# A change to a kernel

A Trainium2 kernel in Tile for eight cores. Each change is traced through the code before it is run; then its result is given, and at the end why.

## The inputs

From the reference program:

~~~python
kernel_name = 'mk_adj_resnorm_d2_adj_r2_045291'
_drawn_inputs = setup_float32
def setup_float32(seed: int=0):
    np.random.seed(seed)
    _w = jnp.asarray
    def _rec_inputs():
        import jax
        import jax.numpy as jnp
        _gk = jax.random.key(0)
        x = -8.776e-05 + 1 * jax.random.normal(jax.random.fold_in(_gk, 1), (10000, 128), jnp.float32)
        _a = jax.random.bernoulli(jax.random.fold_in(_gk, 2), 0.0002, (10000, 10000))
        _a = jnp.logical_or(_a, jnp.eye(10000, dtype=bool))
        _af = _a.astype(jnp.float32)
        _af = _af * jax.random.uniform(jax.random.fold_in(_gk, 3), (10000, 10000), jnp.float32, 0.05, 1)
        adj = _af
        return (x, adj)
    x, adj = _rec_inputs()
    def _L0_gnn_setup():
        import jax, jax.numpy as jnp
        import numpy as np
        N_USER = 10000
        N_ITEM = 10000
        HID = 128
        key = jax.random.key(0)
        k1, k2, k3, k4, k5, k6, k7 = jax.random.split(key, 7)
        scale = 1.0 / np.sqrt(HID)
        return {'user_feat': jax.random.normal(k1, (N_USER, HID), dtype=jnp.float32), 'item_feat': jax.random.normal(k2, (N_ITEM, HID), dtype=jnp.float32), 'adj': jax.random.uniform(k3, (N_USER, N_ITEM), dtype=jnp.float32), 'W_item': jax.random.uniform(k4, (HID, HID), dtype=jnp.float32, minval=-scale, maxval=scale), 'b_item': jax.random.uniform(k5, (HID,), dtype=jnp.float32, minval=-scale, maxval=scale), 'W_user': jax.random.uniform(k6, (HID, HID), dtype=jnp.float32, minval=-scale, maxval=scale), 'b_user': jax.random.uniform(k7, (HID,), dtype=jnp.float32, minval=-scale, maxval=scale)}
    _L0_gnn_all = _L0_gnn_setup()
    _L0_gnn_in = {k: v for k, v in _L0_gnn_all.items() if k in ('item_feat', 'W_item', 'b_item', 'W_user', 'b_user')}
    del _L0_gnn_all
    def _L1_gnn_setup():
        import jax, jax.numpy as jnp
        import numpy as np
        N = 4096
        F_IN = 128
        F_OUT = 128
        key = jax.random.key(0)
        k1, k2, k3 = jax.random.split(key, 3)
        H = jax.random.normal(k1, (N, F_IN), dtype=jnp.float32)
        A_tilde = jax.random.uniform(k2, (N, N), dtype=jnp.float32)
        limit = np.sqrt(6.0 / (F_IN + F_OUT)).astype(np.float32)
        W = jax.random.uniform(k3, (F_IN, F_OUT), dtype=jnp.float32, minval=-limit, maxval=limit)
        return {'H': H, 'A_tilde': A_tilde, 'W': W}
    _L1_gnn_all = _L1_gnn_setup()
    _L1_gnn_in = {k: v for k, v in _L1_gnn_all.items() if k in ('W',)}
    del _L1_gnn_all
    return {'x': x, 'adj': adj, 'L0_gnn_item_feat': _L0_gnn_in['item_feat'], 'L0_gnn_W_item': _L0_gnn_in['W_item'], 'L0_gnn_b_item': _L0_gnn_in['b_item'], 'L0_gnn_W_user': _L0_gnn_in['W_user'], 'L0_gnn_b_user': _L0_gnn_in['b_user'], 'L1_gnn_W': _L1_gnn_in['W']}
def setup_float32(seed=0):
    import zlib
    import numpy as np
    out = dict(_drawn_inputs(seed))
    spreads = {}
    factors = {}
    for name, (base, spread) in spreads.items():
        noise = np.random.default_rng([zlib.crc32(name.encode()), seed]).standard_normal(out[name].shape)
        drawn = base * np.exp(spread * noise) if base else spread * noise
        out[name] = jnp.asarray(drawn.astype(out[name].dtype))
    for name, factor in factors.items():
        out[name] = (out[name] * factor).astype(out[name].dtype)
    return out
def setup_inputs():
    return {k: jnp.asarray(v).astype(jnp.bfloat16) for k, v in setup_float32(0).items()}
~~~

## The kernel

This version passes the check below.

~~~python
import heapq
import concourse.bass as bass
from concourse import mybir
from concourse.masks import make_identity
BF, F32, U32 = mybir.dt.bfloat16, mybir.dt.float32, mybir.dt.uint32
ACTF = mybir.ActivationFunctionType
ALU = mybir.AluOpType
NT = 10
SLOTS = 42
DEPTH = 3
GROUPS = [list(range(8))]
def input_shard_spec():
    rows = (("core_a", "core_b", "hbm"), None)
    return {"x": rows, "adj": rows}
ORDER = (9, 0, 1, 2, 3, 4, 5, 6, 7, 8)
RELOAD = ((9, 5), (0, 5))
TILES = ORDER + tuple(t for t, _ in RELOAD)
HALVED = (1, 2, 3)
def _plan(slots=SLOTS, t0=8.7, f_end=16.9, a1=24.7, dt=7.75, mm=0.0664, y_lag=7.2, dvt=0.605):
    mms = lambda p: 8 if p < 9 else 7
    seq = [(i, p, h) for i in range(NT) for h in ((1, 2) if i in HALVED else (0,)) for p in range(10)]
    for i, (t, first) in enumerate(RELOAD):
        seq += [(NT + i, p, 0) for p in ORDER[first:]]
    dropped = {(t, p) for t, first in RELOAD for p in ORDER[first:]}
    nload = NT + len(RELOAD)
    arr = [t0, a1, a1 + dt + 1.0] + [None] * (nload - 3)
    clock = {"pe": 0.0, "dve": 0.0}
    tdone, have, l1end, y = {}, {}, [None] * NT, [None] * NT
    nfree, freed = slots, []
    ti = 0
    l1 = [0, 0]
    tr_at, w_at, chain = {}, {}, {}
    done2, order = set(), []
    while len(done2) < 100:
        eng = "pe" if clock["pe"] <= clock["dve"] else "dve"
        now = clock[eng]
        cands = []
        if eng == "dve":
            for t, (k, at) in chain.items():
                cands.append((at, 0, ("c", t, k)))
            if ti < len(seq):
                i, p, h = seq[ti]
                if arr[i] is not None and (h == 2 or nfree > 0 or freed):
                    at = arr[i] - (dt / 2 if h == 1 else 0)
                    if h != 2 and nfree == 0:
                        at = max(at, freed[0])
                    cands.append((at, 1, ("T", i, p, h)))
        else:
            for t, at in tr_at.items():
                cands.append((at, 0, ("tr", t)))
            for t, at in w_at.items():
                cands.append((at, 0, ("w", t)))
            i, p = l1
            t = ORDER[i] if i < NT else None
            if (t, p) in tdone:
                f = 0 if i else t0 + (f_end - t0) * (p + 1) / 10 + 2.2
                cands.append((max(f, tdone[t, p]), 1, ("l1", t, p)))
            best = None
            for t in ORDER:
                if l1end[t] is None:
                    continue
                for p in ORDER:
                    if (t, p) not in done2 and y[p] is not None and (t, p) in have:
                        k = (max(y[p], have[t, p], now), 2, ("l2", t, p))
                        if best is None or k[0] < best[0]:
                            best = k
            if best:
                cands.append(best)
        live = [c for c in cands if c[0] <= now + 1e-6]
        if not live:
            other = clock["dve" if eng == "pe" else "pe"]
            clock[eng] = min([c[0] for c in cands] + [max(other, now) + 0.05])
            continue
        _, _, op = min(live, key=lambda c: (c[1], c[0]))
        order.append(op)
        kind, t = op[0], op[1]
        if kind == "T":
            i, p, h = op[1:]
            t = TILES[i]
            if h != 2:
                if nfree > 0:
                    nfree -= 1
                else:
                    heapq.heappop(freed)
            clock[eng] = now + (0.34 if h else 0.74 if t == 9 else dvt)
            if h != 1:
                tdone[t, p] = have[t, p] = clock[eng] + 0.1
                if p == 9 and i + 3 < nload:
                    arr[i + 3] = max(arr[i + 2] + dt + 0.73, clock[eng] + 1.8 + dt)
            ti += 1
        elif kind == "c":
            if op[2] == 0:
                clock[eng] = now + 0.73
                chain[t] = (1, now + 0.73 + 0.65)
            else:
                del chain[t]
                clock[eng] = now + 0.53
                y[t] = now + 0.53 + y_lag + (0.6 if t == ORDER[0] else 0)
        elif kind == "tr":
            del tr_at[t]
            clock[eng] = now + 0.07
            w_at[t] = now + 0.5
        elif kind == "w":
            del w_at[t]
            clock[eng] = now + 0.27
            chain[t] = (0, now + 0.27 + 0.35)
        elif kind == "l1":
            clock[eng] = now + mms(op[2]) * mm
            if op[1:] in dropped:
                del have[op[1:]]
                heapq.heappush(freed, clock[eng] + 0.2)
            l1[1] += 1
            if op[2] == 9:
                l1[:] = [l1[0] + 1, 0]
                l1end[t] = clock[eng]
                tr_at[t] = clock[eng] + 0.45
        else:
            clock[eng] = now + mms(op[2]) * mm
            done2.add(op[1:])
            heapq.heappush(freed, clock[eng] + 0.2)
    cutoff = next(i for i, op in enumerate(order) if op[0] == "l2" and op[2] == ORDER[-1])
    rest = [op for op in order[cutoff:] if op[0] == "l2"]
    assert len(rest) == len(order) - cutoff
    rem = {}
    for op in rest:
        rem.setdefault(op[1], []).append(op)
    tiles, mixed = sorted(rem, key=lambda t: (len(rem[t]), t)), []
    if NT - 1 in tiles[-3:]:
        tiles.remove(NT - 1)
        tiles.insert(NT - 4, NT - 1)
    for k, t in enumerate(tiles):
        due = round((k + 1) * (len(rest) - 4) / len(tiles))
        while len(mixed) + len(rem[t]) < due:
            fillers = [u for u in tiles[k + 1:] if len(rem[u]) > 1]
            if not fillers:
                break
            busy = tiles[k - 1] % 3 if k and mixed[-1][1] == tiles[k - 1] else -1
            filler = max(fillers, key=lambda u: (u % 3 != busy, len(rem[u])))
            mixed.append(rem[filler].pop(0))
        mixed += rem[t]
    return order[:cutoff] + mixed
def _kts(p):
    if p < 9:
        return [(2 * h + cc, par, 4 * h + 2 * cc + par, 38 * h + 4 * p + 2 * cc + par)
                for h in range(2) for cc in range(2) for par in range(2)]
    return [(0, 0, 0, 36), (0, 1, 1, 37), (1, 0, 2, 74), (1, 1, 3, 75), (2, 0, 4, 76), (2, 1, 5, 77)]
def kernel(tc, ins, outs):
    nc = tc.nc
    x, adj, feat = ins["x"], ins["adj"], ins["L0_gnn_item_feat"]
    out = outs[0]
    order = _plan()
    with (
        tc.sbuf_pool(name="const", bufs=1) as cp,
        tc.sbuf_pool(name="raw", bufs=3) as rp,
        tc.sbuf_pool(name="pieces", bufs=SLOTS) as pp,
        tc.sbuf_pool(name="small", bufs=3) as sp,
        tc.psum_pool(name="acc2", bufs=1) as ps2,
        tc.psum_pool(name="acc1", bufs=2) as ps1,
        tc.psum_pool(name="epi", bufs=1) as pse,
        tc.psum_pool(name="epo", bufs=2) as pso,
    ):
        ident = cp.tile([128, 128], BF, name="ident")
        make_identity(nc, ident[:])
        zero = cp.tile([128, 512], BF, name="zero")
        nc.vector.memset(zero[:], 0.0)
        eps = cp.tile([128, 1], F32, name="eps")
        nc.vector.memset(eps[:], 1e-5)
        warm = cp.tile([128, 1], F32, name="warm")
        nc.scalar.activation(out=warm[:], in_=eps[:], func=ACTF.Sqrt)
        one_row = cp.tile([1, 128], BF, name="one_row")
        nc.vector.memset(one_row[:], 1.0)
        b_rows = cp.tile([1, 2, 128], BF, name="b_rows")
        biases = cp.tile([128, 2, 128], BF, name="biases")
        wi_n = cp.tile([128, 128], BF, name="wi_n")
        wu_n = cp.tile([128, 128], BF, name="wu_n")
        w1 = cp.tile([128, 128], BF, name="w1")
        xs = cp.tile([128, NT, 128], BF, name="xs")
        def load_params():
            g = nc.gpsimd
            g.memset(fleft[:], 0.0)
            g.memset(xs[96:128, 9, :], 0.0)
            for dst, src in short_x_parts():
                g.dma_start(out=dst, in_=src)
            g.dma_start(out=fleft[0::8, 0:128],
                        in_=bass.AP(feat, 1248 * 128, [[1250 * 128, 8], [128, 2], [1, 128]]))
            g.dma_start(out=fleft[0::8, 128:129], in_=ones16[:])
            g.memset(feats[:, :, 128:129], 1.0)
            nc.scalar.dma_start(out=b_rows[:, 0, :], in_=bass.AP(ins["L0_gnn_b_item"], 0, [[0, 1], [1, 128]]))
            nc.scalar.dma_start(out=b_rows[:, 1, :], in_=bass.AP(ins["L0_gnn_b_user"], 0, [[0, 1], [1, 128]]))
            nc.scalar.dma_start(out=wi_n[:], in_=ins["L0_gnn_W_item"][:, :])
            nc.scalar.dma_start(out=wu_n[:], in_=ins["L0_gnn_W_user"][:, :])
        def x_parts(lo, hi):
            for s in range(8):
                h, q = divmod(s, 4)
                yield (xs[16 * s:16 * s + 16, lo:hi, :],
                       bass.AP(x, (38 * h + 4 * lo + q) * 128, [[76 * 128, 16], [4 * 128, hi - lo], [1, 128]]))
        def short_x_parts():
            for s in range(6):
                row, step = (38 * (s // 2) + 36 + s % 2, 76) if s < 4 else (1216 + s - 4, 2)
                yield xs[16 * s:16 * s + 16, 9, :], bass.AP(x, row * 128, [[step * 128, 16], [1, 128]])
            yield xs[96:98, 9, :], x[1248:1250, :]
        def late_parts():
            yield from x_parts(2, 4)
            yield from x_parts(4, 9)
            yield w1[:], ins["L1_gnn_W"][:, :]
        feats = cp.tile([128, 78, 129], BF, name="feats")
        fleft = cp.tile([128, 129], BF, name="fleft")
        yt = [cp.tile([128, 8 if t < 9 else 6, 128], BF, name=f"yt{t}") for t in range(NT)]
        yleft = cp.tile([128, 128], BF, name="yleft")
        nc.gpsimd.memset(yleft[:], 0.0)
        ones16 = cp.tile([16, 1], BF, name="ones16")
        nc.vector.memset(ones16[:], 1.0)
        def after(op, gate):
            tc.add_manual_dep(op.ins, gate.ins.name,
                              mybir.DependencyInfo(mybir.DependencyClass.Sync, mybir.DependencyReason.DATA),
                              reason="placed by hand")
        bulk, held = [], {}
        def bulk_load(out, in_):
            d = nc.sync.dma_start(out=out, in_=in_)
            size = out.shape[0] * out.shape[1]
            ahead = size
            for prev, n in reversed(bulk):
                ahead += n
                if ahead > DEPTH * 128 * 2500:
                    after(d, prev)
                    held["by"] = prev
                    break
            bulk.append((d, size))
            return d
        gates, late = {}, late_parts()
        def load(i):
            t = TILES[i]
            raw = rp.tile([128, 4, 2500], BF, name="raw")
            for q in range(4):
                if t < 9 or q < 2:
                    row, step = 4 * t + q, 38
                elif q == 2:
                    row, step = 1216, 1
                else:
                    nc.vector.memset(raw[:, 3, :].bitcast(U32), 0)
                    for a in range(4):
                        nc.gpsimd.dma_start(out=raw[32 * a:32 * a + 2, 3, :],
                                          in_=bass.AP(adj, 1248 * 10000 + 2500 * a, [[10000, 2], [1, 2500]]))
                    continue
                src = bass.AP(adj, row * 10000, [[2500, 4], [step * 10000, 32], [1, 2500]])
                gates[i, q] = bulk_load(raw[:, q, :], src)
                if i >= 2:
                    part = next(late, None)
                    if part is not None:
                        after(nc.sync.dma_start(out=part[0], in_=part[1]), held["by"])
            return raw
        def load_feats():
            st = rp.tile([128, 78, 128], BF, name="raw")
            later = []
            for n, (lo, hi) in enumerate(((0, 8), (38, 46), (8, 16), (46, 54), (16, 24), (54, 62),
                                          (24, 32), (62, 70), (32, 38), (70, 76))):
                src = bass.AP(feat, lo * 128, [[1250 * 128, 8], [76 * 128, 16], [1, (hi - lo) * 128]])
                bulk_load(st[:, lo:hi, :].rearrange("p s k -> p (s k)"), src)
                if n < 6:
                    nc.scalar.copy(out=feats[:, lo:hi, 0:128], in_=st[:, lo:hi, :])
                else:
                    later.append((lo, hi))
            src = bass.AP(feat, 1216 * 128, [[1250 * 128, 8], [2 * 128, 16], [1, 2 * 128]])
            nc.sync.dma_start(out=st[:, 76:78, :].rearrange("p s k -> p (s k)"), in_=src)
            later.append((76, 78))
            return [(feats[:, lo:hi, 0:128], st[:, lo:hi, :]) for lo, hi in later]
        pieces, lefts = {}, {}
        def transposes(t, p, raw, part):
            rw = raw[:].rearrange("p q n -> p (q n)").bitcast(U32)
            rq = rw.rearrange("p (qh x) -> p qh x", qh=8)
            body = rq[:, :, 0:608].rearrange("p qh (d hc cc) -> p hc cc qh d", d=16, hc=2)
            def put(dst, c, n, src):
                o = dst[:].rearrange("p c m two -> p (c m two)").bitcast(U32).rearrange("p (c m) -> p c m", m=128)[:, c:c + n]
                if t < 9:
                    lo, hi = ((0, 4), (0, 2), (2, 4))[part]
                    nc.vector.transpose(out=o.rearrange("p c (hb q d) -> p c q d hb", hb=2, q=4)[:, :, lo:hi],
                                        in_=src(2 * lo, 2 * hi))
                else:
                    nc.vector.transpose(out=o[:, :, 0:64].rearrange("p c (hb q d) -> p c q d hb", hb=2, q=2), in_=src(0, 4))
                    nc.vector.transpose(out=o[:, :, 64:96].rearrange("p c (hb d) -> p c d hb", hb=2), in_=src(4, 6))
                    nc.vector.transpose(out=o[:, :, 96:128], in_=src(6, 8))
            if part != 2:
                pieces[t, p] = pp.tile([128, 4, 128, 2], BF, name="pc")
            pc = pieces[t, p]
            if p < 9:
                put(pc, 0, 4, lambda a, b: body[:, :, 2 * p:2 * p + 2, a:b])
                return
            put(pc, 0, 2, lambda a, b: body[:, :, 18, a:b])
            put(pc, 2, 1, lambda a, b: rq[:, a:b, 608:624])
            if part != 1:
                lsrc = raw[:].rearrange("p q (h x) -> p (q h) x", h=2)[:, :, 1248:1250].unsqueeze(3).broadcast_to([128, 8, 2, 8])
                ldst = pc[:, 3, 0:64, :].rearrange("p a b -> p (a b)")
                if t < 9:
                    nc.vector.transpose(out=ldst.rearrange("p (hb q d) -> p q d hb", hb=2, q=4), in_=lsrc)
                else:
                    nc.vector.transpose(out=ldst[:, 0:64].rearrange("p (hb q d) -> p q d hb", hb=2, q=2), in_=lsrc[:, 0:4])
                    nc.vector.transpose(out=ldst[:, 64:96].rearrange("p (hb d) -> p d hb", hb=2), in_=lsrc[:, 4:6])
                    nc.vector.transpose(out=ldst[:, 96:128], in_=lsrc[:, 6:8])
        acc2 = [ps2.tile([128, 512], F32, name=f"acc2_{b}") for b in range(3)]
        x1d = cp.tile([128, NT, 128], F32, name="x1d")
        deg = cp.tile([128, NT, 2], F32, name="deg")
        w3 = cp.tile([128, 3, 128], BF, name="w3")
        acc1, zt, xts, os_, chains = {}, {}, {}, {}, {}
        with tc.collective(replica_groups=GROUPS, shared_outs=[y[:] for y in yt] + [yleft[:]], sems=11) as cc:
            def mm1(t, p):
                if p == 0:
                    acc1[t] = ps1.tile([128, 129], F32, name="acc1")
                kts = _kts(p)
                for n, (c, par, _, f) in enumerate(kts):
                    nc.tensor.matmul(acc1[t][:], lhsT=pieces[t, p][:, c, :, par], rhs=feats[:, f, :],
                                     start=(p == 0 and n == 0), stop=False)
                if p == 9:
                    left = pieces[t, 9][:, 3, 0:64, :].rearrange("p a b -> p (a b)")
                    nc.tensor.matmul(acc1[t][:], lhsT=left, rhs=fleft[:], start=False, stop=True)
            def epi1_transpose(t):
                a = acc1[t]
                zb = sp.tile([128, 128], BF, name="zb")
                nc.scalar.copy(out=zb[:], in_=a[:, 0:128])
                rs = deg[:, t, 0:1]
                nc.scalar.copy(out=rs, in_=a[:, 128:129])
                bb = sp.tile([128, 128], BF, name="bb")
                nc.scalar.activation(out=bb[:], in_=biases[:, 0, :], func=ACTF.Copy, scale=rs)
                ztp = pse.tile([128, 128], BF, name="ztp")
                nc.tensor.transpose(ztp[:], zb[:], ident[:])
                z = sp.tile([128, 128], BF, name="zt")
                nc.scalar.copy(out=z[:], in_=ztp[:])
                nc.scalar.activation(out=deg[:, t, 1:2], in_=rs, func=ACTF.Copy, scale=1e-5)
                zt[t] = (z, bb)
            def epi1_user(t):
                xtp = pse.tile([128, 128], BF, name="ztp")
                nc.tensor.transpose(xtp[:], xs[:, t, :], ident[:])
                xt = sp.tile([128, 128], BF, name="xt")
                nc.scalar.copy(out=xt[:], in_=xtp[:])
                xts[t] = xt[:]
            def epi1_rest(t):
                z, bb = zt[t]
                n = 128 if t < 9 else 98
                o = pso.tile([128, 128], F32, name="o")
                nc.tensor.matmul(o[:], lhsT=ident[:], rhs=biases[:, 1, :], start=True, stop=False)
                nc.tensor.matmul(o[:], lhsT=xts[t], rhs=w3[:, 1, :], start=False, stop=False)
                nc.tensor.matmul(o[:], lhsT=ident[:], rhs=bb[:], start=False, stop=False)
                nc.tensor.matmul(o[:], lhsT=z[:], rhs=w3[:, 0, :], start=False, stop=True)
                os_[t] = (o, n)
            def chain(t):
                o, n = os_[t]
                v = sp.tile([128, 128], F32, name="v")
                nc.vector.scalar_tensor_tensor(out=v[:n], in0=o[:n], scalar=0.0, in1=xs[:n, t, :], op0=ALU.max, op1=ALU.add)
                st = sp.tile([128, nc.vector.BN_STATS_DIM], F32, name="st")
                nc.vector.bn_stats(out=st[:n], in_=v[:n])
                mv = sp.tile([128, nc.vector.BN_AGGR_DIM], F32, name="mv")
                nc.vector.bn_aggr(out=mv[:n], in_=st[:n])
                sd = sp.tile([128, 1], F32, name="sd")
                nc.scalar.activation(out=sd[:n], in_=mv[:n, 1:2], func=ACTF.Sqrt, scale=deg[:n, t, 0:1], bias=deg[:n, t, 1:2])
                yield
                r2 = sp.tile([128, 2], F32, name="r2")
                nc.vector.reciprocal(out=r2[:n, 0:1], in_=sd[:n])
                yb = cp.tile([128, 128], BF, name="send", bufs=4)
                nc.vector.tensor_scalar(out=yb[:n], in0=v[:n], scalar1=mv[:n, 0:1], scalar2=r2[:n, 0:1],
                                        op0=ALU.subtract, op1=ALU.mult)
                nc.vector.tensor_tensor(out=r2[:n, 1:2], in0=r2[:n, 0:1], in1=deg[:n, t, 0:1], op=ALU.mult)
                ns = 8 if t < 9 else 6
                inc = cc.remote_dma_broadcast_einops(
                    yt[t][:], yb[0:16 * ns], remote_sem=cc.sems[t],
                    repeat="R (s d) k -> S (R d) s k", sizes=dict(s=ns, d=16))
                cc.wait_inc(cc.sems[t], inc, acquire=[yt[t][:]])
                if t == 9:
                    inc = cc.remote_dma_broadcast_einops(
                        yleft[0::8], yb[96:98], remote_sem=cc.sems[10], repeat="R p k -> S (R p) k")
                    cc.wait_inc(cc.sems[10], inc, acquire=[yleft[:]])
                nc.gpsimd.tensor_scalar(out=x1d[:n, t, :], in0=v[:n], scalar1=mv[:n, 0:1], scalar2=r2[:n, 1:2],
                                        op0=ALU.subtract, op1=ALU.mult)
                yield
            def mm2(t, p):
                n = 128 if t < 9 else 98
                a = acc2[t % 3][:, (t // 3) * 128:(t // 3) * 128 + n]
                for c, par, ys, _ in _kts(p):
                    nc.tensor.matmul(a, lhsT=yt[p][:, ys, :], rhs=pieces[t, p][:, c, 0:n, par],
                                     start=False, stop=False, skip_group_check=True)
                if p == 9:
                    left = pieces[t, 9][:, 3, 0:64, :].rearrange("p a b -> p (a b)")
                    nc.tensor.matmul(a, lhsT=yleft[:], rhs=left[:, 0:n], start=False, stop=True, skip_group_check=True)
            def warm_up(n, gate=None):
                for i in range(n):
                    m = nc.tensor.matmul(acc2[i % 3][:], lhsT=zero[:, 0:128], rhs=zero[:], start=False, stop=False, skip_group_check=True)
                    if gate is not None and i == 0:
                        after(m, gate)
            def w_transposes():
                tp = pse.tile([128, 3, 128], BF, name="ztp")
                for i, src in enumerate((wi_n[:], wu_n[:], xs[:, ORDER[0], :])):
                    nc.tensor.transpose(tp[:, i, :], src, ident[:])
                nc.vector.tensor_copy(out=w3[:], in_=tp[:])
                for i in range(2):
                    o = pso.tile([128, 128], F32, name="o")
                    nc.tensor.matmul(o[:], lhsT=one_row[:], rhs=b_rows[:, i, :], start=True, stop=True)
                    nc.vector.tensor_copy(out=biases[:, i, :], in_=o[:])
                xts[ORDER[0]] = w3[:, 2, :]
            raws = {}
            def transpose_op(i, p, part):
                transposes(TILES[i], p, raws[i], part)
                if p == 9 and part != 1 and i + 3 < NT + len(RELOAD):
                    raws[i + 3] = load(i + 3)
            left2 = {t: 10 for t in range(NT)}
            last_send = max(i for i, op in enumerate(order) if op[0] == "c")
            with tc.manual_schedule(engines={mybir.EngineType.PE, mybir.EngineType.DVE, mybir.EngineType.SP}):
                raws[0] = load(0)
                load_params()
                feat_copies = load_feats()
                raws[1] = load(1)
                for dst, src in x_parts(0, 2):
                    after(nc.gpsimd.dma_start(out=dst, in_=src), gates[1, 0])
                raws[2] = load(2)
                for b in range(3):
                    nc.tensor.matmul(acc2[b][:], lhsT=zero[:, 0:128], rhs=zero[:], start=True, stop=False, skip_group_check=True)
                warm_up(8, gates[0, 1])
                for op in order[:last_send + 1]:
                    kind, t = op[:2]
                    if kind == "T":
                        transpose_op(*op[1:])
                        if op[1:3] == (0, 9):
                            for dst, src in feat_copies:
                                nc.vector.tensor_copy(out=dst, in_=src)
                    elif kind == "l1":
                        mm1(t, op[2])
                        if op[2] == (8 if t == ORDER[1] else 4) and t != ORDER[0]:
                            epi1_user(t)
                        if op[1:] == (ORDER[0], 8):
                            w_transposes()
                    elif kind == "tr":
                        epi1_transpose(t)
                    elif kind == "w":
                        epi1_rest(t)
                        if t in ORDER[:3]:
                            warm_up((20, 2, 5)[ORDER.index(t)])
                    elif kind == "c":
                        if op[2] == 0:
                            chains[t] = chain(t)
                        next(chains[t])
                    else:
                        mm2(t, op[2])
                        left2[t] -= 1
        outk, pos = {}, 0
        flat = feats[:].rearrange("p s k -> p (s k)")
        for t in range(NT):
            n = 8 if t < 9 else 6
            outk[t] = flat[:, pos:pos + n * 128].rearrange("p (s k) -> p s k", k=128)
            pos += n * 128
        obs = rp.tile([128, NT, 128], BF, name="raw")
        outl = cp.tile([16, 128], BF, name="outl")
        with tc.collective(replica_groups=GROUPS, shared_outs=[feats[:], outl[:]], sems=11) as cc:
            def epi2(t):
                a2 = sp.tile([128, 128], BF, name="zb")
                nc.scalar.copy(out=a2[:], in_=acc2[t % 3][:, (t // 3) * 128:(t // 3) * 128 + 128])
                yield
                n = 128 if t < 9 else 98
                o = pso.tile([128, 128], F32, name="o")
                nc.tensor.matmul(o[:], lhsT=a2[:], rhs=w1[:], start=True, stop=True)
                u = sp.tile([128, 128], F32, name="v")
                nc.vector.scalar_tensor_tensor(out=u[:n], in0=o[:n], scalar=0.0, in1=x1d[:n, t, :], op0=ALU.max, op1=ALU.add)
                st = sp.tile([128, nc.vector.BN_STATS_DIM], F32, name="st")
                nc.vector.bn_stats(out=st[:n], in_=u[:n])
                mv = sp.tile([128, nc.vector.BN_AGGR_DIM], F32, name="mv")
                nc.vector.bn_aggr(out=mv[:n], in_=st[:n])
                yield
                r = sp.tile([128, 2], F32, name="r2")
                nc.scalar.activation(out=r[:n, 0:1], in_=mv[:n, 1:2], func=ACTF.Sqrt, bias=deg[:n, t, 1:2])
                nc.vector.reciprocal(out=r[:n, 1:2], in_=r[:n, 0:1])
                ob = obs[:, t, :]
                nc.vector.tensor_scalar(out=ob[:n], in0=u[:n], scalar1=mv[:n, 0:1], scalar2=r[:n, 1:2],
                                        op0=ALU.subtract, op1=ALU.mult)
                ns = 8 if t < 9 else 6
                inc = cc.remote_dma_broadcast_einops(
                    outk[t], ob[0:16 * ns], remote_sem=cc.sems[t],
                    repeat="R (s d) k -> S (R d) s k", sizes=dict(s=ns, d=16))
                cc.wait_inc(cc.sems[t], inc, acquire=[outk[t]])
                if t == 9:
                    inc = cc.remote_dma_broadcast_einops(
                        outl[:], ob[96:98], remote_sem=cc.sems[10], repeat="R p k -> S (R p) k")
                    cc.wait_inc(cc.sems[10], inc, acquire=[outl[:]])
                store(t)
                yield
            def store(t):
                if t == 9:
                    nc.sync.dma_start(out=bass.AP(out, 1248 * 128, [[1250 * 128, 8], [128, 2], [1, 128]]), in_=outl[:])
                    nc.sync.dma_start(out=bass.AP(out, 1216 * 128, [[1250 * 128, 8], [2 * 128, 16], [1, 256]]),
                                      in_=outk[t][:, 4:6, :].rearrange("p s k -> p (s k)"))
                w = 4 if t < 9 else 2
                nc.sync.dma_start(out=bass.AP(out, 4 * t * 128, [[1250 * 128, 8], [38 * 128, 32], [1, w * 128]]),
                                  in_=outk[t][:, 0:2 * w, :].rearrange("p (h s) k -> p h (s k)", h=2))
            with tc.manual_schedule(engines={mybir.EngineType.PE, mybir.EngineType.DVE, mybir.EngineType.Activation}):
                active = []
                def advance():
                    for a in list(active):
                        a[1] += 1
                        if a[1] >= a[2][0]:
                            a[2].pop(0)
                            next(a[0])
                            if not a[2]:
                                active.remove(a)
                for op in order[last_send + 1:]:
                    if op[0] == "T":
                        transpose_op(*op[1:])
                        continue
                    t, p = op[1:]
                    mm2(t, p)
                    left2[t] -= 1
                    if left2[t] == 0:
                        g = epi2(t)
                        next(g)
                        advance()
                        active.append([g, 0, [1, 4]])
                    else:
                        advance()
                for a in active:
                    if len(a[2]) == 2:
                        next(a[0])
                for a in active:
                    next(a[0])
~~~

## The check

Each version is built for the chip and then run in the instruction-level simulator with its race detector on. The run must end, and the outputs must be finite and agree with the reference within bounds. A version can fail by a data race, a semaphore race, a deadlock, NaN or inf, wrong values, a read of memory that it has not written, or a refusal by the build. The simulator fills memory that was never written with NaN and refuses most reads of bytes that still belong to an earlier tile. Tile gives a tile its slot at its first write; tiles of one tag take their slots in the order in which the code first writes them, while other ready work may be reordered; a deadlock over slots is found when the kernel is built.

## Change 1, to the kernel above

~~~diff
--- before.py
+++ after.py
@@ -134,8 +134,8 @@
             fillers = [u for u in tiles[k + 1:] if len(rem[u]) > 1]
             if not fillers:
                 break
-            busy = tiles[k - 1] % 3 if k and mixed[-1][1] == tiles[k - 1] else -1
-            filler = max(fillers, key=lambda u: (u % 3 != busy, len(rem[u])))
+            busy = (k - 1) % 3 if k and mixed[-1][1] == tiles[k - 1] else -1
+            filler = max(fillers, key=lambda u: (tiles.index(u) % 3 != busy, len(rem[u])))
             mixed.append(rem[filler].pop(0))
         mixed += rem[t]
     return order[:cutoff] + mixed
@@ -199,10 +199,6 @@
                 row, step = (38 * (s // 2) + 36 + s % 2, 76) if s < 4 else (1216 + s - 4, 2)
                 yield xs[16 * s:16 * s + 16, 9, :], bass.AP(x, row * 128, [[step * 128, 16], [1, 128]])
             yield xs[96:98, 9, :], x[1248:1250, :]
-        def late_parts():
-            yield from x_parts(2, 4)
-            yield from x_parts(4, 9)
-            yield w1[:], ins["L1_gnn_W"][:, :]
         feats = cp.tile([128, 78, 129], BF, name="feats")
         fleft = cp.tile([128, 129], BF, name="fleft")
         yt = [cp.tile([128, 8 if t < 9 else 6, 128], BF, name=f"yt{t}") for t in range(NT)]
@@ -227,6 +223,9 @@
                     break
             bulk.append((d, size))
             return d
+        def late_parts():
+            yield from x_parts(1, 9)
+            yield w1[:], ins["L1_gnn_W"][:, :]
         gates, late = {}, late_parts()
         def load(i):
             t = TILES[i]
@@ -244,10 +243,12 @@
                     continue
                 src = bass.AP(adj, row * 10000, [[2500, 4], [step * 10000, 32], [1, 2500]])
                 gates[i, q] = bulk_load(raw[:, q, :], src)
-                if i >= 2:
+                if i >= 1:
                     part = next(late, None)
                     if part is not None:
-                        after(nc.sync.dma_start(out=part[0], in_=part[1]), held["by"])
+                        d = nc.sync.dma_start(out=part[0], in_=part[1])
+                        if "by" in held:
+                            after(d, held["by"])
             return raw
         def load_feats():
             st = rp.tile([128, 78, 128], BF, name="raw")
@@ -296,9 +297,19 @@
                     nc.vector.transpose(out=ldst[:, 0:64].rearrange("p (hb q d) -> p q d hb", hb=2, q=2), in_=lsrc[:, 0:4])
                     nc.vector.transpose(out=ldst[:, 64:96].rearrange("p (hb d) -> p d hb", hb=2), in_=lsrc[:, 4:6])
                     nc.vector.transpose(out=ldst[:, 96:128], in_=lsrc[:, 6:8])
+        finish = {}
+        for op in order:
+            if op[0] == "l2":
+                finish.pop(op[1], None)
+                finish[op[1]] = True
+        place = {t: divmod(k, 3)[::-1] for k, t in enumerate(finish)}
+        def acc2_of(t, n=128):
+            bank, col = place[t]
+            return acc2[bank][:, 128 * col:128 * col + n]
         acc2 = [ps2.tile([128, 512], F32, name=f"acc2_{b}") for b in range(3)]
         x1d = cp.tile([128, NT, 128], F32, name="x1d")
         deg = cp.tile([128, NT, 2], F32, name="deg")
+        uts = cp.tile([128, 8, 128], BF, name="uts")
         w3 = cp.tile([128, 3, 128], BF, name="w3")
         acc1, zt, xts, os_, chains = {}, {}, {}, {}, {}
         with tc.collective(replica_groups=GROUPS, shared_outs=[y[:] for y in yt] + [yleft[:]], sems=11) as cc:
@@ -332,12 +343,32 @@
                 xt = sp.tile([128, 128], BF, name="xt")
                 nc.scalar.copy(out=xt[:], in_=xtp[:])
                 xts[t] = xt[:]
+            def users():
+                tp = pse.tile([128, 8, 128], BF, name="ztp")
+                for k in range(8):
+                    nc.tensor.transpose(tp[:, k, :], xs[:, k + 1, :], ident[:])
+                yield
+                xt = cp.tile([128, 8, 128], BF, name="xt8")
+                nc.scalar.copy(out=xt[:], in_=tp[:])
+                yield
+                os8 = [pso.tile([128, 4, 128], F32, name="o") for _ in range(2)]
+                for k in range(8):
+                    o = os8[k // 4][:, k % 4]
+                    nc.tensor.matmul(o, lhsT=ident[:], rhs=biases[:, 1, :], start=True, stop=False)
+                    nc.tensor.matmul(o, lhsT=xt[:, k, :], rhs=w3[:, 1, :], start=False, stop=True)
+                yield
+                for k in range(2):
+                    nc.scalar.copy(out=uts[:, 4 * k:4 * k + 4], in_=os8[k][:])
+                yield
             def epi1_rest(t):
                 z, bb = zt[t]
                 n = 128 if t < 9 else 98
                 o = pso.tile([128, 128], F32, name="o")
-                nc.tensor.matmul(o[:], lhsT=ident[:], rhs=biases[:, 1, :], start=True, stop=False)
-                nc.tensor.matmul(o[:], lhsT=xts[t], rhs=w3[:, 1, :], start=False, stop=False)
+                if t in xts:
+                    nc.tensor.matmul(o[:], lhsT=ident[:], rhs=biases[:, 1, :], start=True, stop=False)
+                    nc.tensor.matmul(o[:], lhsT=xts[t], rhs=w3[:, 1, :], start=False, stop=False)
+                else:
+                    nc.tensor.matmul(o[:], lhsT=ident[:], rhs=uts[:, t - 1, :], start=True, stop=False)
                 nc.tensor.matmul(o[:], lhsT=ident[:], rhs=bb[:], start=False, stop=False)
                 nc.tensor.matmul(o[:], lhsT=z[:], rhs=w3[:, 0, :], start=False, stop=True)
                 os_[t] = (o, n)
@@ -372,7 +403,7 @@
                 yield
             def mm2(t, p):
                 n = 128 if t < 9 else 98
-                a = acc2[t % 3][:, (t // 3) * 128:(t // 3) * 128 + n]
+                a = acc2_of(t, n)
                 for c, par, ys, _ in _kts(p):
                     nc.tensor.matmul(a, lhsT=yt[p][:, ys, :], rhs=pieces[t, p][:, c, 0:n, par],
                                      start=False, stop=False, skip_group_check=True)
@@ -400,13 +431,14 @@
                 if p == 9 and part != 1 and i + 3 < NT + len(RELOAD):
                     raws[i + 3] = load(i + 3)
             left2 = {t: 10 for t in range(NT)}
+            us = users()
             last_send = max(i for i, op in enumerate(order) if op[0] == "c")
             with tc.manual_schedule(engines={mybir.EngineType.PE, mybir.EngineType.DVE, mybir.EngineType.SP}):
                 raws[0] = load(0)
                 load_params()
                 feat_copies = load_feats()
                 raws[1] = load(1)
-                for dst, src in x_parts(0, 2):
+                for dst, src in x_parts(0, 1):
                     after(nc.gpsimd.dma_start(out=dst, in_=src), gates[1, 0])
                 raws[2] = load(2)
                 for b in range(3):
@@ -420,9 +452,9 @@
                             for dst, src in feat_copies:
                                 nc.vector.tensor_copy(out=dst, in_=src)
                     elif kind == "l1":
+                        if op[1:] == (ORDER[1], 8):
+                            epi1_user(t)
                         mm1(t, op[2])
-                        if op[2] == (8 if t == ORDER[1] else 4) and t != ORDER[0]:
-                            epi1_user(t)
                         if op[1:] == (ORDER[0], 8):
                             w_transposes()
                     elif kind == "tr":
@@ -430,11 +462,15 @@
                     elif kind == "w":
                         epi1_rest(t)
                         if t in ORDER[:3]:
-                            warm_up((20, 2, 5)[ORDER.index(t)])
+                            warm_up((20, 0, 0)[ORDER.index(t)])
+                        if t in ORDER[1:3]:
+                            next(us)
                     elif kind == "c":
                         if op[2] == 0:
                             chains[t] = chain(t)
                         next(chains[t])
+                        if t in ORDER[1:3] and op[2] == 0:
+                            next(us)
                     else:
                         mm2(t, op[2])
                         left2[t] -= 1
@@ -449,7 +485,7 @@
         with tc.collective(replica_groups=GROUPS, shared_outs=[feats[:], outl[:]], sems=11) as cc:
             def epi2(t):
                 a2 = sp.tile([128, 128], BF, name="zb")
-                nc.scalar.copy(out=a2[:], in_=acc2[t % 3][:, (t // 3) * 128:(t // 3) * 128 + 128])
+                nc.scalar.copy(out=a2[:], in_=acc2_of(t))
                 yield
                 n = 128 if t < 9 else 98
                 o = pso.tile([128, 128], F32, name="o")
~~~

### Trace

1. The hunks in order:
   - `_plan`: filler choice uses `tiles.index(u) % 3` and `(k - 1) % 3`. It reorders trailing `l2` ops only.
   - `late_parts` moves below `bulk_load` and yields `x_parts(1, 9)`, then `w1`. It writes `xs` and `w1`.
   - `load`: late parts go out from `i >= 1`, with a guarded `held["by"]`.
   - `finish`, `place`, `acc2_of`: new columns for the layer-2 sums in the three `acc2` banks.
   - `uts`, a new [128, 8, 128] BF tile in `cp`.
   - `users()`: a four-stage generator using tags `ztp` (PSUM), `xt8` and `o` (PSUM), writing `uts`.
   - `epi1_rest`: reads `xts[t]` if present, else `uts[:, t - 1, :]`.
   - `mm2` and `epi2`: `acc2_of` replaces `t % 3`.
   - `us = users()`; the gpsimd x load shrinks to `x_parts(0, 1)`.
   - `epi1_user` runs only at `(ORDER[1], 8)`, before `mm1`.
   - The `w` branch: `warm_up` counts become (20, 0, 0), and `next(us)` runs for `ORDER[1:3]`. The `c` branch: `next(us)` for the same tiles when `op[2] == 0`.

2. Filler choice. `tiles` holds every tile of `rem`, and `fillers` is a slice of it, so `tiles.index(u)` always finds an entry. When `k` is 0, `busy` is -1. The ops permuted are all `l2`, and each tile still appears the same number of times. No index error arises.

3. Who writes `xs` now? Slot 0 comes from `x_parts(0, 1)` on gpsimd, slot 9 from a memset in `load_params` and from `short_x_parts`, and slots 1 to 8 from `late`. `x_parts` yields 8 parts, so `late` has 9 with `w1`. `load(1)` is tile 0 with q = 0..3 and issues 4; `load(2)` issues 4 more; `load(3)` issues `w1`. All of slots 1..8 are thus issued before the op loop starts. The first reader, stage 1 of `users`, is traced inside that loop, so Tile orders it behind the loads. `late_parts` is a closure over `x_parts`, which is defined earlier. This closes.

4. `held["by"]`: at `i == 1` it may be absent, and the code tests `if "by" in held`. The dependency is only pacing, so skipping it loses no data order.

5. `acc2` placement. `finish.pop` then reinsert orders tiles by their last `l2`. With k = 0, `divmod(0,3)[::-1]` is (0, 0); k = 4 gives (1, 1); k = 9 gives (0, 3). Bank 0 holds columns 0, 128, 256 and 384, ending at 512 fp32 = 2 KiB. Banks 1 and 2 hold three each. No two tiles share a pair. All bits were set by the `start=True` zero matmuls over 512 columns, so `start=False` matmuls add onto 0. `mm2` and `epi2` use the same function. Tile 9 writes 98 columns while `epi2` reads 128; the remaining 30 hold zeros, because every bank was zeroed over all 512 columns. The placement closes.

6. PSUM sizes. `tp` [128, 8, 128] BF is 2048 bytes, one bank. Each `os8` tile [128, 4, 128] F32 is 2048 bytes, one bank. Pools: 3 + 2 + 1 + 2 = 8 banks. In `os8`, each column group opens with `start=True` and ends with `stop=True` before the next opens. The Trainium skill's PSUM page says `first_mm` clears bits, not data, over the bank, so a finished group keeps its values. Nothing fails here.

7. The stages of `us`, counted against the calls. Stage 1 transposes into `tp`; stage 2 copies to `xt8`; stage 3 runs matmuls into `os8`; stage 4 holds the only writes of `uts`: `nc.scalar.copy(out=uts[:, 4 * k:4 * k + 4], in_=os8[k][:])`. `ORDER[1:3]` is (0, 1), so the calls occur at: `w` of tile 0, `c` 0 of tile 0, `w` of tile 1, `c` 0 of tile 1. That makes four calls, so `uts` is written at the fourth.

8. Question: which tile first reads `uts`? `epi1_rest(t)` tests `if t in xts`. `xts` receives key 9 in `w_transposes` (`xts[ORDER[0]]`) and key 0 from `epi1_user`, since `if op[1:] == (ORDER[1], 8)` matches only tile 0. For tile 9 and tile 0 the first branch is taken. Tile 1 is not in `xts`, so its call takes `nc.tensor.matmul(o[:], lhsT=ident[:], rhs=uts[:, t - 1, :], start=True, stop=False)` with index 0.

9. How many stages have run when tile 1's `w` arrives? `_plan` creates `chain[t] = (0, ...)` only when `w` of `t` is popped, so `c` 0 of tile 1 comes strictly after `w` of tile 1. Earlier calls can only be those of tile 0, at most two. Inside the `w` branch the order is `epi1_rest(t)`, then `warm_up`, then `next(us)`. So at the read of `uts[:, 0, :]`, at best stages 1 and 2 have been traced. Stage 3 follows directly after the read and stage 4 waits for `c` 0 of tile 1.

10. Could another line fill `uts` earlier? The declaration `uts = cp.tile([128, 8, 128], BF, name="uts")` has no memset beside it, and no load or other copy names it. Could reordering place the ACT copy first? The read is traced first, so the copy is a write after a read and must follow the matmul. PE is also in a manual schedule, so its order is the code's. The read therefore meets bytes nobody has written, in a tile that has not even had the first write that would give it a slot. The planned times do not affect this, since it follows from the order `w` before `c`.

11. Later tiles: tile 2's `w` follows the fourth call in the likely order, and `uts[:, t - 1]` for t = 1..8 matches `xs[:, k + 1]`. Those indices are right.

12. Tag `o`: `os8` needs both slots of `pso`, and the second is held by tile 1's `o` until `chain(1)` reads it on VectorE. Could that lock? It would require a transpose before `c` 0 of tile 1 to wait on a PE op behind `os8`; whether the plan yields one depends on a long simulation, not settled here. Tag `ztp` has one slot, and tile 1's transpose in `tr` waits for the stage 2 copy on ScalarE, which is traced earlier if `c` 0 of tile 0 precedes it.

13. Weighing. The lock in step 12 is only possible. Step 9's fault is certain on every schedule: the first `epi1_rest` without an `xts` entry consumes `uts` two stages early. If the bytes were let through they would be NaN, reaching tile 1's rows, but the read of unwritten memory comes first. The forecast is a failure by a read of a tile never written.

Verdict before the run: it reads memory that it has not written, or goes out of bounds (chance of passing: 3 in 100).

### Result

The version read memory that it had not written, or went out of bounds.

~~~text
concourse.bass_interp.WorkerFailure: Worker process crashed during simulation: 1 (exit code 1), 2 (exit code 1), 3 (exit code 1), 4 (exit code 1), 5 (exit code 1), 6 (exit code 1), 7 (exit code 1), 8 (exit code 1)
Worker 1 raised RuntimeError: Attempt to read data for sbuf tensor uts_158 (id: 33) accessed memory that's uninitialized
(The other workers' errors are in this exception's `raised`, and on stderr.)
~~~

## Trying a fix

Steps 9 and 10 found this: all eight workers refuse `uts_158`, which tile 1's `epi1_rest` reads before the fourth `next(us)` writes it. Tile 1 needs its own `xts` entry, as tile 0 has; narrowing `epi1_user` to `(ORDER[1], 8)` removed it. The batch then starts serving at tile 2.

~~~diff
--- before.py
+++ after.py
@@ -453,5 +453,5 @@
                                 nc.vector.tensor_copy(out=dst, in_=src)
                     elif kind == "l1":
-                        if op[1:] == (ORDER[1], 8):
+                        if t in ORDER[1:3] and op[2] == 8:
                             epi1_user(t)
                         mm1(t, op[2])
~~~

Tile 1 now takes the `xts` branch, and tile 2's `w` should follow the fourth `next(us)`. The patch adds one transpose in tag `ztp` and a second `xt`, for which `sp` has three buffers; no pool grows. The remaining risk is the one of step 12: the second tile of `os8` waits for `c` 0 of tile 1. About ten dropped pieces are free by then, so the transposes before it should need nothing from the blocked TensorE. Chance of passing: 85 in 100.

The patched version was refused by the build.

~~~text
(StreamTranspose: I-246)Source Kernel "test_kernel:timed_kernel"File "kernel.py",line 280 [INTERNAL_ERROR] [NCC_IXCG824] StreamTranspose src pattern num_elem must be 1 - Please open a support ticket at https:/issues/new. You may also be able to obtain more information using the 'XLA_IR_DEBUG' and 'XLA_HLO_DEBUG' environment variables.
~~~

### A second try, on top of the first

The `uts_158` message is gone, and nothing in this run contradicts the first cause; the refusal is of another kind. By the hunk headers line 280 is tile 9's `in_=src(0, 4)` transpose, first emitted for `(9, 0)`. For `p < 9` its source `body[:, :, 2 * p:2 * p + 2, a:b]` walks four free dimensions, in words: 2 at step 19, 2 at step 1, 4 at step 625, 16 at step 38. None merge. The message omits which `num_elem` must be 1; likely the fourth. Neither the change nor the first try wrote that line, so why the kernel above passed stays open. The source can shrink to three dimensions, as `p == 9` uses. Splitting in the caller covers both of `put`'s branches.

~~~diff
--- before.py
+++ after.py
@@ -285,5 +285,6 @@
             pc = pieces[t, p]
             if p < 9:
-                put(pc, 0, 4, lambda a, b: body[:, :, 2 * p:2 * p + 2, a:b])
+                for h in range(2):
+                    put(pc, 2 * h, 2, lambda a, b: body[:, h, 2 * p:2 * p + 2, a:b])
                 return
             put(pc, 0, 2, lambda a, b: body[:, :, 18, a:b])
~~~

Each half keeps 2 columns, so sources have the shape that `p == 9` already passes with, and every column still holds whole groups of 32 elements in the same order. The values are unchanged and no tile grows; VectorE gets more instructions. The risks are that the missing index in the message means another dimension, and that a fault in the order of `os8` was hidden behind the refusal. Chance of passing: 60 in 100.

The patched version passed the check.

The run confirms both patches together, not on a chip. The first cures the read of `uts`; the second satisfies the build. No run tested the split alone. Tile 1 leaves the batch, which still computes its unread slice, and VectorE issues more transposes. In the first try, "all eight workers refuse `uts_158`" is too strong: the message names `uts_158` for worker 1; for the others it prints exit code 1.

## Why change 1 failed

A read must follow a write; the rule comes from the check, and the order from the code. In the kernel before change 1, `epi1_user` filled `xts` for every tile except 9, which `w_transposes` filled. A chip, not run, would be harmed: its matmul would add whatever bytes lay in that slot to tile 1's rows.

The build's refusal is a separate matter, on lines that change 1 did not touch. The message says only that a `num_elem` of the transpose's source must be 1; that it means the fourth dimension is inferred. Sources of three free dimensions pass for `p < 9`, where four were refused. The split is the only difference between the refused version and the passing one, which fits that reading. The runs do not show why the same lines passed in the kernel above.

The trace in hindsight. The forecast was right. Steps 8 and 9 decided it.

Step 4 is false: at `i == 1` "it may be absent". `load_feats` runs before `load(1)`. Its first bulk load sums 131,072 + 3 × 320,000 = 1,091,072, above `DEPTH * 128 * 2500` = 960,000, so `held["by"]` is set already. This is harmless.

Step 12 left a possible lock over tag `o` open. The failing run settles it, since a deadlock over slots is found when the kernel is built and that version was already being simulated; the patched version has the same `os8` slots and call points and ran to the end. Step 11's "likely order" for tile 2 was a guess about `_plan`; the patched version reads `uts` first at tile 2 and passes. No step examined the transposes, which the first try's build refused.

To carry over. When a staged generator replaces per-tile work, count its advances up to the first consumer, including the order of statements within one branch, and check that the stage that writes the buffer has run by then.
